# A change to a kernel

A Trainium2 kernel in Tile. Each change is traced through the code before it is run; then its result is given, and at the end why.

## The inputs

The reference program's inputs, by name, type and shape:

~~~text
x: float32 [3125, 64]
src: int32 [100000]
dst: int32 [100000]
edge_attr_128: float32 [100000, 128]
edge_attr_64: float32 [100000, 64]
edge_type_32: int32 [100000]
L0_gnn_relation_weight: float32 [32, 64, 64]
L0_gnn_res_w1: float32 [64, 64]
L0_gnn_res_w2: float32 [64, 64]
L2_gnn_W_f: float32 [256, 64]
L2_gnn_b_f: float32 [64]
L2_gnn_W_s: float32 [256, 64]
L2_gnn_b_s: float32 [64]
L3_gnn_W1l: float32 [64, 320]
L3_gnn_b1l: float32 [320]
L3_gnn_W1r: float32 [64, 320]
L3_gnn_b1r: float32 [320]
L3_gnn_att1: float32 [5, 64]
L3_gnn_bias1: float32 [64]
L3_gnn_W2l: float32 [64, 320]
L3_gnn_b2l: float32 [320]
L3_gnn_W2r: float32 [64, 320]
L3_gnn_b2r: float32 [320]
L3_gnn_att2: float32 [5, 64]
L3_gnn_bias2: float32 [64]
L3_gnn_Wfc: float32 [64, 64]
L3_gnn_bfc: float32 [64]
~~~

## The kernel

This version passes the check below. Parts that the changes do not touch are left out, as marked.

~~~python
from contextlib import ExitStack
from types import SimpleNamespace
import numpy as np
import concourse.bass as bass
import concourse.tile as tile
from concourse import mybir
from concourse.bass import ds
from concourse._compat import with_exitstack
F32 = mybir.dt.float32
I32 = mybir.dt.int32
I16 = mybir.dt.int16
U8 = mybir.dt.uint8
BF = mybir.dt.bfloat16
# ... lines 14 to 16 left out
ET = mybir.EngineType
PSUM = bass.MemoryType.PSUM
DRAM = bass.MemoryType.DRAM
P = 128
D = 64
R = 32
H = 5
T = 4
# ... lines 25 to 29 left out
W = 25
# ... lines 31 to 37 left out
def any_order(ctx: ExitStack, tc: tile.TileContext, a: dict, out: bass.AP):
    nc = tc.nc
    N = out.shape[0]
    NP = a["x"].shape[0]
    NB = NP // P
    NC = a["src"].shape[1]
# ... lines 44 to 76 left out
    with tc.tile_pool(name="prep", bufs=1) as prep, tc.tile_pool(name="prep_ps", bufs=1, space=PSUM) as pps:
# ... lines 78 to 87 left out
        HC = NC // 2
# ... lines 89 to 92 left out
        ends = prep.tile([HC, 2, 2], F32)
        nc.vector.tensor_reduce(ends[:, 0, :], rows, AX.X, OP.min)
        nc.vector.tensor_reduce(ends[:, 1, :], rows, AX.X, OP.max)
        eps_ = pps.tile([P, 2, NC], F32)
        for s in range(2):
            for h in range(2):
                nc.tensor.transpose(eps_[:, s, h * HC:(h + 1) * HC], ends[:, s, h:h + 1].to_broadcast([HC, P]),
# ... lines 100 to 103 left out
        nc.vector.tensor_scalar(lo, pcol, float(P), None, op0=OP.mult)
        hi = prep.tile([P, 1], F32)
        nc.vector.tensor_scalar(hi, lo, float(P), None, op0=OP.add)
# ... lines 107 to 141 left out
        step = prep.tile([P, NB], F32)
# ... lines 143 to 163 left out
    n_items = nc.values_load(total, min_val=1, max_val=NB * NC,
                             skip_runtime_bounds_check_because="every edge ends in a block")
# ... lines 166 to 181 left out
    def ends_of(work, c, b):
# ... lines 183 to 185 left out
        m = work.tile([P, T, P], F32, tag="ends")
# ... lines 187 to 189 left out
    def ends_t_of(work, psum, m, mask):
        pt = psum.tile([P, T, P], F32, tag="pt")
        for t in range(T):
            nc.tensor.transpose(pt[:, t, :], m[:, t, :], ident)
        mt = work.tile([P, T, P], F32, tag="ends_t")
        nc.scalar.activation(mt, pt, AF.Copy)
# ... lines 196 to 198 left out
        nc.scalar.activation(neg, pt, AF.Identity, bias=neg_col, scale=-NEG)
# ... lines 200 to 259 left out
    with tc.tile_pool(name="a0", bufs=1) as a0:
# ... lines 261 to 299 left out
        with tc.tile_pool(name="n0", bufs=1) as work, tc.tile_pool(name="n0w", bufs=3) as roll, \
# ... lines 301 to 312 left out
            for b in range(NB):
                pt = psum.tile([P, P], F32)
                nc.tensor.transpose(pt, hs[:, b].rearrange("p s d -> p (s d)"), ident)
                ht = roll.tile([P, P], F32)
                nc.scalar.activation(ht, pt, AF.Copy)
# ... lines 318 to 421 left out
    with tc.tile_pool(name="a3", bufs=1) as a3:
# ... lines 423 to 463 left out
            with tc.tile_pool(name="w3", bufs=2) as work, tc.tile_pool(name="p3", bufs=1, space=PSUM) as psum:
# ... lines 465 to 512 left out
        with tc.tile_pool(name="n4", bufs=1) as work, tc.tile_pool(name="np4", bufs=2, space=PSUM) as psum:
# ... lines 514 to 521 left out
            full = N // P
            nc.sync.dma_start(out[:full * P].rearrange("(b p) d -> p b d", p=P), x[:, :full, :])
            if N % P:
                nc.sync.dma_start(out[full * P:], x[:N % P, full, :])
def done_after(n, e, b):
    nch = -(-e // (2 * EC)) * 2
    return nch if b * P >= n else min(nch, -(-b * P * e // (n * EC)) + 2)
class Background:
    def __init__(self, lanes=1, rest=0):
        self.tasks, self.lanes, self.rest = [], lanes, rest
    def add(self, *tasks):
        self.tasks += [[task, 0] for task in tasks]
    def add_next(self, *tasks):
        self.tasks[self.lanes:self.lanes] = [[task, 0] for task in tasks]
    def step(self, n=1):
        for _ in range(n):
            for entry in self.tasks[:self.lanes]:
                if entry[1]:
                    entry[1] -= 1
                    continue
                got = next(entry[0], self)
                if got is self:
                    self.tasks.remove(entry)
                elif got:
                    entry[1] = self.rest
class Streams:
    def __init__(self, *streams):
        self.streams = streams
    def step(self, n=1):
        for _ in range(n):
            for stream in self.streams:
                stream.step()
    def finish(self):
        while any(stream.tasks for stream in self.streams):
# ... lines 556 to 569 left out
    nc.vector.tensor_scalar(t.bitcast(I32), v.bitcast(I32), 1, None, op0=OP.arith_shift_right)
# ... lines 571 to 580 left out
def some_blocks(nb, most=6):
    runs, b = [], 0
    while b < nb:
        n = max(1, min(most, (nb - b) // 2))
        runs.append((b, b + n))
        b += n
    return runs
@with_exitstack
def in_order(ctx: ExitStack, tc: tile.TileContext, a: dict, out: bass.AP, s0, stop=None):
    nc = tc.nc
    N = out.shape[0]
    NP = a["x"].shape[0]
    NB = NP // P
    NC = a["src"].shape[1]
    NG = NC // G
    E = s0.E
# ... lines 597 to 599 left out
    RUNS = some_blocks(NB)
# ... lines 601 to 609 left out
    def window_regs(engines, g):
        _, regs = nc.values_load_multi_w_load_instructions(
            s0.win[0:1, g * G:(g + 1) * G], engines=engines, min_val=0, max_val=N - 1,
            skip_runtime_bounds_check_because="every edge ends in a node")
        return regs
    def gather(out_, table, index, c, t):
        if c * EC + t * P < E:
# ... lines 617 to 645 left out
    def finish(v):
        full = N // P
        nc.sync.dma_start(out[:full * P].rearrange("(b p) d -> p b d", p=P), v[:, :full, :])
        if N % P:
            nc.sync.dma_start(out[full * P:], v[:N % P, full, :])
# ... lines 651 to 661 left out
    with tc.tile_pool(name="w0", bufs=2) as work, tc.tile_pool(name="b0", bufs=1) as bgp, \
# ... lines 663 to 665 left out
        bg = Background()
# ... lines 667 to 736 left out
        def sums(p):
            j = p % 2 * 2
            nc.vector.tensor_reduce(grp[p // 2]["att"][:, :, j:j + 2].rearrange("p t j -> p j t"), st[p]["th"], AX.X, OP.add)
        def count_edges(p, jj):
            c = 2 * p + jj
            lo1, hi1 = st[p]["cnt"][jj]
            if c % G == 0:
                grp[p // 2]["ends"] = window_regs([ET.DVE, ET.Activation], p // 2)
            end = grp[p // 2]["ends"][c % G]
# ... lines 746 to 756 left out
        def spread(g):
            rep = work.tile([P, T, G, 32], F32, bufs=1)
            nc.scalar.activation(rep, grp[g]["att"][:, :, :, None].to_broadcast([P, T, G, 32]), AF.Copy)
            grp[g]["rep"] = rep
# ... lines 761 to 774 left out
        def softmax(g):
            s = grp[g]
            res = s["res"]
            pt = work.tile([P, T, P], F32, bufs=1)
            nc.vector.tensor_tensor_reduce(pt.rearrange("p t e -> p (t e)"), s["pl"].rearrange("p t e -> p (t e)"),
                                           s["neg"], 1.0, high, OP.add, OP.min, res[:, D:D + 1])
            nc.scalar.activation(pt, pt, AF.Exp, bias=res[:, D:D + 1], scale=-1.0, accum_out=res[:, D + 1:D + 2])
            s["pt"] = pt
        def turn_back(g):
            pb = psum.tile([P, T, P], F32)
            for t in range(T):
                nc.tensor.transpose(pb[:, t, :], grp[g]["pt"][:, t, :], ident)
            pw = work.tile([P, T, P], F32, bufs=1)
            nc.scalar.activation(pw, pb, AF.Copy)
            grp[g]["pw"] = pw
        def gather_up(g):
            s = grp[g]
            po = psum.tile([P, D], F32, tag="pl")
            for j in range(G):
                gf = s["gs"][j].bitcast(F32)
                for t in range(T):
                    nc.tensor.matmul(po[j * 32:(j + 1) * 32, :], s["pw"][:, t, j * 32:(j + 1) * 32], gf[:, t, 96:],
                                     start=(t == 0), stop=(t == T - 1))
            s["po"] = po
        def put(g):
            s = grp.pop(g)
            nc.vector.tensor_copy(s["res"][:, :D], s["po"])
            ends = window_regs([ET.SP], g)
            for j in range(G):
                nc.sync.dma_start(sums0[j % 2][ds(ends[j], W), :D + 3], s["res"][j * 32:j * 32 + W, :D + 3])
        def finish0(b0, b1):
# ... lines 806 to 840 left out
            for b in range(b0, b1):
                pt = psum.tile([P, P], F32, tag="bg")
                nc.tensor.transpose(pt, hs[:, b - b0].rearrange("p s d -> p (s d)"), ident)
                yield 1
                ht = bgp.tile([P, P], F32)
                nc.scalar.activation(ht, pt, AF.Copy)
                yield 1
                pr = psum.tile([P, 2, D], F32, tag="bg")
# ... lines 849 to 876 left out
        runs = list(RUNS)
        for i in range(NPR + 2):
# ... lines 879 to 881 left out
            if i % 2 == 0 and g >= 0:
                spread(g)
# ... lines 884 to 890 left out
            if i % 2 and g >= 0:
                gather_up(g)
# ... lines 893 to 902 left out
            if i < NPR:
# ... lines 904 to 909 left out
                sums(i)
                st.pop(i)
            bg.step()
            if i % 2 == 0 and g >= 0:
                turn_back(g)
            if i % 2 and g >= 0:
                put(g)
                while runs and (g + 1) * G >= done_after(N, E, runs[0][1]):
                    bg.add(finish0(*runs.pop(0)))
# ... lines 919 to 945 left out
    def stack_steps(psum, vp, i, vt, bufs=1):
        pt = psum.tile([P, 2, P], BF, name="pvt", tag="bg", bufs=bufs)
        for s in range(2):
            nc.tensor.transpose(pt[:, s, :], vp[:, i, 2 * s:2 * s + 2, :].rearrange("p s d -> p (s d)"), ident_b)
        yield 1
        nc.scalar.activation(vt, pt, AF.Copy)
# ... lines 952 to 964 left out
    HC = H * K2
    GW = D + 3 * HC // 2
    HN = H * W
# ... lines 968 to 972 left out
    with tc.tile_pool(name="a1", bufs=1) as a1, tc.tile_pool(name="w1", bufs=3) as work, \
            tc.tile_pool(name="b1", bufs=1) as bgp, tc.tile_pool(name="p1", bufs=1, space=PSUM) as psum, \
# ... lines 975 to 980 left out
        bg = Background(2)
# ... lines 982 to 1051 left out
        def after(k, all_of_it=False):
            if k >= 0:
                behind.append(after_steps(k))
            while behind:
# ... lines 1056 to 1060 left out
        runs = list(RUNS)
        bg.add(weights2())
        for k in range(-5, 4 * NB + 1):
# ... lines 1064 to 1071 left out
            if k > 3 * NB and k - 3 * NB == runs[0][1]:
                bg.add(norm2(*runs.pop(0)))
# ... lines 1074 to 1081 left out
    for layer in (1, 2):
        gat.append(SimpleNamespace(
            table=dram.tile([NP, GW], I32, name=f"table3_{layer}"),
            win=dram.tile([NP * 3, HC // 2], I32, name=f"win3_{layer}"),
            sums=sums3[layer - 1],
# ... lines 1087 to 1154 left out
    with tc.tile_pool(name="w2", bufs=2) as work, tc.tile_pool(name="b2", bufs=1) as bgp, \
# ... lines 1156 to 1165 left out
        ends, starts = Background(), Background()
        bg = Streams(ends, starts)
        for layer in (1, 2):
            starts.add(weights3(bgp, layer))
        def group(g):
            relr = work.tile([P, G * EC], I16)
            nc.sync.dma_start(relr, s0.rel_d[g * G:(g + 1) * G].rearrange("(o j) k -> o (j k)", o=1).to_broadcast([P, G * EC]))
            grp[g] = dict(relr=relr, ends=window_regs([ET.SP], g))
# ... lines 1174 to 1181 left out
        def load(c):
# ... lines 1183 to 1191 left out
            nc.sync.dma_start(xw[:75], win2[ds(grp[g]["ends"][c % G] * 3, 75)])
# ... lines 1193 to 1221 left out
        def gather_up(c):
            g = grp[c // G]
            j = c % G
            if j == 0:
                po = psum.tile([P, D], F32)
                g["po"] = po
            for t in range(T):
                nc.tensor.matmul(g["po"][j * 32:(j + 1) * 32, :], g["m"][:, j, t, :], st[c]["gate"][:, t, :],
                                 start=(t == 0), stop=(t == T - 1))
            st.pop(c)
        def put(g):
            s = grp.pop(g)
            res = work.tile([P, D], F32)
            nc.vector.tensor_copy(res, s["po"])
            for j in range(G):
                nc.sync.dma_start(sums2[j % 2][ds(s["ends"][j], W)], res[j * 32:j * 32 + W])
        def finish2(b0, b1):
            n = b1 - b0
            v = bgp.tile([P, 2, 6, D], F32, name="v")[:, :, :n]
            xb = x[:, b0:b1, :]
            yield from [None] * 12
            for i in range(2):
                nc.sync.dma_start(v[:, i], rows_of(sums2[i], b0, b1))
            yield from [None] * 12
            nc.vector.tensor_tensor(v[:, 0], v[:, 0], v[:, 1], op=OP.add)
            yield
            nc.vector.tensor_tensor(v[:, 0], v[:, 0], xb, op=OP.add)
            yield
            nc.vector.scalar_tensor_tensor(xb, v[:, 0], 0.0, xb, op0=OP.max, op1=OP.add)
            yield
            yield from norm_steps(bgp, x, b0, b1, x)
            if stop != "L2":
                starts.add(pre3(bgp, psum, 1, x, b0, b1))
        AHEAD = 4
        runs = list(RUNS)
        for i in range(-AHEAD, NC + 4):
            at = lambda off: 0 <= i + off < NC
            if at(AHEAD):
                load(i + AHEAD)
            bg.step()
            if at(1):
                if (i + 1) % G == 0:
                    matrices((i + 1) // G)
                product_of(i + 1)
            bg.step()
            if at(-3):
                gather_up(i - 3)
            bg.step()
            if at(0):
                logarithms(i)
            bg.step(2)
            if at(-1):
                gates(i - 1)
            bg.step()
            if at(-2):
                messages(i - 2)
            bg.step()
            if at(-3) and (i - 3) % G == G - 1:
                put((i - 3) // G)
                while runs and i - 2 >= done_after(N, E, runs[0][1]):
                    ends.add(finish2(*runs.pop(0)))
        bg.finish()
    if stop == "L2":
        finish(x)
        return
    K = D + 1
    fcw = weight_tiles(late, D, "fcw")
    def weights_fc(room):
        w2 = loads(room, "fc_w", [P, D], a["fc_w2"])
        b3 = loads(room, "fc_b", [3, D], a["fc_b3"])
        yield from [None] * 8
        yield from weight_steps(room, w2, b3, fcw, D)
    def attend(layer):
        s3 = gat[layer - 1]
        v = x if layer == 1 else hid
        with tc.tile_pool(name="w3", bufs=2) as work, tc.tile_pool(name="b3", bufs=1) as bgp, \
                tc.tile_pool(name="p3", bufs=1, space=PSUM) as psum, tc.manual_schedule():
            wins3 = [work.tile([P, HC // 2], I32, name=f"win{i}", bufs=1) for i in range(5)]
            for xw in wins3:
                nc.vector.memset(xw, 0)
            fifth_far = bgp.tile([P, 1], F32)
            nc.vector.tensor_scalar(fifth_far, fifth, -MASK, None, op0=OP.mult)
            wo = bgp.tile([P, 3, D], F32)
            for i in range(3):
                n = min(P, H * K - i * P)
                nc.sync.dma_start(wo[:n, i, :], a[f"gat_wo{layer}"][i * P:i * P + n])
# ... lines 1308 to 1314 stand in the diff
            def group(g):
                relr = work.tile([P, G * EC], I16)
                nc.sync.dma_start(relr, s0.rel_d[g * G:(g + 1) * G].rearrange("(o j) k -> o (j k)", o=1).to_broadcast([P, G * EC]))
                m3 = work.tile([P, G * EC], BF)
                neg = work.tile([P, G * EC], BF)
                grp[g] = dict(ends=window_regs([ET.SP], g), m3=m3, neg=neg, relr=relr)
            def ends_of(g):
                nc.vector.tensor_scalar(grp[g]["m3"], grp[g]["relr"], third, None, op0=OP.is_equal)
            def others(c):
                s, j = grp[c // G], slice(c % G * EC, (c % G + 1) * EC)
                nc.scalar.activation(s["neg"][:, j], s["relr"][:, j], AF.Abs, scale=MASK, bias=fifth_far)
# ... lines 1326 to 1332 stand in the diff
                nc.sync.dma_start(xw[:75], s3.win[ds(grp[c // G]["ends"][c % G] * 3, 75)])
                st[c] = dict(gx=gx, xw=xw)
            def z(c, half):
                s = st[c]
                pz = psum.tile([P, 2, 512], F32, bufs=2)
                s["pz", half] = pz
                gxb, xwb, j = s["gx"].bitcast(BF), s["xw"].bitcast(BF), c % G
                for tt in range(2):
                    t = half * 2 + tt
                    for k in range(3):
                        nc.tensor.matmul(pz[:, tt, :HC], ident_b, gxb[:, t, 2 * D + k * HC:2 * D + (k + 1) * HC],
                                         start=(k == 0), stop=False)
                    nc.tensor.matmul(pz[:, tt, :HC], grp[c // G]["m3"][:, j * EC + t * P:j * EC + (t + 1) * P], xwb,
# ... lines 1346 to 1352 stand in the diff
            def sums(c, half):
                s = st[c]
                if half == 0:
                    al = work.tile([P, T, H], F32, bufs=3)
                    s["al"] = al
                nc.vector.tensor_reduce(s["al"][:, half * 2:half * 2 + 2, :],
                                        s["zt", half].rearrange("p t (h d) -> p t h d", h=H), AX.X, OP.add)
            def spread(c):
                rep = work.tile([P, T, W, H], F32)
                nc.scalar.activation(rep, st[c]["al"][:, :, None, :].to_broadcast([P, T, W, H]), AF.Copy)
                st[c]["rep"] = rep
            def turn(c):
                pl = psum.tile([HN, T, P], F32)
                for t in range(T):
                    nc.tensor.transpose(pl[:, t, :], st[c]["rep"][:, t].rearrange("p n h -> p (n h)"), ident)
                st[c]["pl"] = pl
# ... lines 1369 to 1375 stand in the diff
                nc.scalar.activation(pt, pt, AF.Exp, bias=res[:, D:D + 1], scale=-1.0, accum_out=res[:, D + 1:D + 2])
                s["res"], s["pt"] = res, pt
            def turn_back(c):
                pb = psum.tile([P, T, HN], F32, name="pb", tag="back")
                for t in range(T):
                    nc.tensor.transpose(pb[:, t, :], st[c]["pt"][:, t, :], ident[:HN, :HN])
                pw = work.tile([P, T, HN], F32)
                nc.scalar.activation(pw, pb, AF.Copy)
                st[c]["pw"] = pw
            def gather_up(c):
                s = st[c]
                po = psum.tile([HN, D], F32, name="po", tag="back")
                gxf = s["gx"].bitcast(F32)
                for t in range(T):
                    nc.tensor.matmul(po, s["pw"][:, t, :], gxf[:, t, :D], start=(t == 0), stop=(t == T - 1))
                s["po"] = po
            def put(c):
                s = st.pop(c)
                nc.scalar.activation(s["res"][:, :D], s["po"], AF.Copy)
                nc.sync.dma_start(s3.sums[c % 2][ds(grp[c // G]["ends"][c % G] * H, HN), :D + 2], s["res"][:, :D + 2])
            def finish3(b0, b1):
                n = b1 - b0
                q = bgp.tile([P, 2, RUN3, H, SW], F32, name="sums")[:, :, :n]
                w = bgp.tile([P, 3, RUN3, H], F32, name="wq")[:, :, :n]
                t = bgp.tile([P, 3, RUN3, H], F32, name="tq")[:, :, :n]
                ag = bgp.tile([P, RUN3, H, K], F32, name="ag")[:, :n]
                yield from [None] * 14
                for i in range(2):
                    nc.sync.dma_start(q[:, i], s3.sums[i][b0 * P * H:b1 * P * H].rearrange("(b p h) d -> p b h d", p=P, h=H))
                yield from [None] * 28
                top = s3.top[:, b0:b1, :]
                big, den, inv = (t[:, i] for i in range(3))
                nc.vector.tensor_tensor(big, q[:, 0, :, :, D], q[:, 1, :, :, D], op=OP.min)
                yield
                nc.vector.tensor_tensor(big, big, top, op=OP.min)
                yield
                nc.vector.tensor_tensor(w[:, 2], big, top, op=OP.subtract)
                for i in range(2):
                    nc.vector.tensor_tensor(w[:, i], big, q[:, i, :, :, D], op=OP.subtract)
                yield 1
                nc.scalar.activation(w, w, AF.Exp)
                yield 1
                for i in range(2):
                    nc.vector.tensor_tensor(t[:, i], w[:, i], q[:, i, :, :, D + 1], op=OP.mult)
                yield
                nc.vector.tensor_tensor(den, t[:, 0], t[:, 1], op=OP.add)
                yield
                nc.vector.tensor_tensor(den, den, w[:, 2], op=OP.add)
                yield
                nc.vector.tensor_scalar(inv, den, 1e-16, None, op0=OP.add)
                yield
                nc.vector.reciprocal(inv, inv)
                yield
                nc.vector.tensor_scalar(inv, inv, 1.0 / H, None, op0=OP.mult)
                yield
                nc.vector.tensor_tensor(ag[:, :, :, D], den, inv, op=OP.mult)
                nc.vector.tensor_tensor(w, w, inv[:, None].to_broadcast([P, 3, n, H]), op=OP.mult)
                yield
                for i in range(n):
                    agi = ag[:, i, :, :D]
                    for h in range(H):
                        nc.scalar.activation(ag[:, i, h, :D], v[:, b0 + i, :], AF.Copy, scale=w[:, 2, i, h:h + 1])
                        yield
                        for k in range(2):
# ... lines 1440 to 1445 stand in the diff
                    flat = ag[:, i].rearrange("p h k -> p (h k)")
                    at = bgp.tile([P, 3, P], F32, name="at")
                    pt = psum.tile([P, 3, P], F32, name="pt", tag="ends")
                    for k in range(3):
                        m = min(P, H * K - k * P)
                        nc.tensor.transpose(pt[:m, k, :], flat[:, k * P:k * P + m], ident)
                    yield 1
                    nc.scalar.activation(at[:, :2], pt[:, :2], AF.Copy)
                    nc.scalar.activation(at[:H * K - 2 * P, 2], pt[:H * K - 2 * P, 2], AF.Copy)
                    yield 1
                    po = psum.tile([P, D], F32, name="po3", tag="ends")
                    for k in range(3):
                        m = min(P, H * K - k * P)
                        nc.tensor.matmul(po, at[:m, k, :], wo[:m, k, :], start=(k == 0), stop=(k == 2))
                    yield 1
                    o = bgp.tile([P, D], F32, name="o")
                    nc.vector.tensor_tensor(o, po, bias, op=OP.add)
                    yield
                    nc.vector.tensor_scalar(hid[:, b0 + i, :], o, 0.0, None, op0=OP.max)
                    yield
                if stop == f"G{layer}":
                    return
                if layer == 1:
                    starts.add(pre3(bgp, psum, 2, hid, b0, b1))
                else:
                    starts.add(last(b0, b1))
            def last(b0, b1):
                n = b1 - b0
                vp = bgp.tile([P, RUN3, 4, D], BF, name="vp")
                r1 = bgp.tile([P, RUN3, D], F32, name="vr1")
                yield from part_steps(vp[:, :n], hid[:, b0:b1, :], r1[:, :n])
                for i in range(n):
                    vt = bgp.tile([P, 2, P], BF, name="vt")
                    yield from stack_steps(psum, vp, i, vt)
                    pf = psum.tile([P, D], F32, name="pf", tag="bg", bufs=1)
                    product(pf, vt, fcw)
                    yield 1
                    nc.vector.tensor_tensor(x[:, b0 + i, :], x[:, b0 + i, :], pf, op=OP.add)
                    yield
                yield from norm_steps(bgp, x, b0, b1, x)
                full = min(b1, N // P)
                if full > b0:
                    nc.sync.dma_start(rows_of(out, b0, full), x[:, b0:full, :])
                if b1 > full:
# ... lines 1490 to 1507 stand in the diff
                bg.step()
                if at(-2):
                    softmax(i - 2)
                bg.step()
                if at(0):
                    sums(i, 0)
                    others(i)
                bg.step(2)
# ... lines 1516 to 1537 stand in the diff
    for layer in (1, 2):
        attend(layer)
        if stop == f"G{layer}":
            finish(hid)
            return
@with_exitstack
def gnn_stack_kernel(ctx: ExitStack, tc: tile.TileContext, a: dict, out: bass.AP, edges, stop=None):
    nc = tc.nc
    N = out.shape[0]
    NP = a["x"].shape[0]
    NB = NP // P
    NC = a["src"].shape[1]
    HC = NC // 2
    const = ctx.enter_context(tc.tile_pool(name="lists", bufs=1))
    dram = ctx.enter_context(tc.tile_pool(name="lists_d", bufs=1, space=DRAM))
    s = SimpleNamespace(E=edges)
    s.rel_d = dram.tile([NC, EC], I16, name="rel_d")
    s.key_d = dram.tile([NC, EC], I16, name="key_d")
    win_d = dram.tile([NC, 1 + T], I32)
    first_d = dram.tile([NC], F32)
    s.table0 = dram.tile([NP * R, RW], I32, name="table0")
    s.sums0 = [dram.tile([NP, SW], F32, name=f"sums0_{i}") for i in range(2)]
    bad_i = const.tile([1, 1], I32)
    pcol_i = const.tile([P, 1], I32)
    nc.gpsimd.iota(pcol_i, pattern=[[0, 1]], base=0, channel_multiplier=1)
    s.iota_i = const.tile([P, P], I16, name="iota_i")
    nc.gpsimd.iota(s.iota_i, pattern=[[1, P]], base=0, channel_multiplier=0)
    s.pcols = const.tile([P, 3], F32, name="pcols")
    nc.vector.tensor_copy(s.pcols[:, 0:1], pcol_i)
    nc.vector.tensor_scalar(s.pcols[:, 1:2], pcol_i, float(P), None, op0=OP.add)
    p32_i = const.tile([P, 1], I32)
    nc.vector.tensor_scalar(p32_i, pcol_i, 31, None, op0=OP.bitwise_and)
    nc.vector.tensor_copy(s.pcols[:, 2:3], p32_i)
    s.ident = const.tile([P, P], F32, name="ident")
    nc.vector.tensor_scalar(s.ident, s.iota_i, s.pcols[:, 0:1], None, op0=OP.is_equal)
    s.ident_b = const.tile([P, P], BF, name="ident_b")
    nc.vector.tensor_scalar(s.ident_b, s.iota_i, s.pcols[:, 0:1], None, op0=OP.is_equal)
    s.minus_b = const.tile([P, P], BF, name="minus_b")
    nc.vector.tensor_scalar(s.minus_b, s.ident, -1.0, None, op0=OP.mult)
    s.iota_b = const.tile([P, P], BF, name="iota_b")
    nc.vector.tensor_copy(s.iota_b, s.iota_i)
    s.iota_w = const.tile([P, W * NB], I16, name="iota_w")
    nc.gpsimd.iota(s.iota_w, pattern=[[1, W * NB]], base=0, channel_multiplier=0)
    s.high = const.tile([P, 1], F32, name="high")
    nc.vector.memset(s.high, HIGH)
    s.x = const.tile([P, NB, D], F32, name="x")
    s.src = const.tile([P, NC, T], I32, name="src")
    s.rel = const.tile([P, NC, T], BF, name="rel")
    s.six = const.tile([P, NC, T], I32, name="six")
    s.lo_key = const.tile([P, NC, T], BF, name="lo_key")
    s.hi_key = const.tile([P, NC, T], F32, name="hi_key")
    s.win = const.tile([1, NC], I32, name="win")
    s.wins = const.tile([1, NC, T], I32, name="wins")
    with ExitStack() as es:
        one = es.enter_context(tc.tile_pool(name="t0", bufs=1))
        psum = es.enter_context(tc.tile_pool(name="t0p", bufs=2, space=PSUM))
        def stacked(src_ap, cols, name, step):
            parts = [one.tile([P, cols], BF, name=f"{name}{i}") for i in range(3)]
            with tc.tile_pool(name=name, bufs=2) as room:
                for c0 in range(0, cols, step):
                    cs = slice(c0, c0 + step)
                    v = room.tile([P, step], F32)
                    nc.sync.dma_start(v, src_ap[:, cs])
                    r1 = room.tile([P, step], F32)
                    split(nc, *(q[:, cs] for q in parts), v, r1)
            return parts
        wh, wm, wlo = stacked(a["rel_w2"], R * D, "wr", 1024)
        w3 = one.tile([P, R * D], BF)
        nc.vector.tensor_copy(w3[:D, :], wh[:D, :])
        nc.vector.tensor_copy(w3[D:, :], wlo[D:, :])
        nc.scalar.dma_start(s.x, a["x"].rearrange("(b p) d -> p b d", p=P))
        xh, xm, xl = stacked(a["xT2"], NP, "xt", 640)
        nc.vector.tensor_copy(xl[D:, :], xh[D:, :])
        nc.vector.tensor_copy(xh[D:, :], xm[D:, :])
        rows = es.enter_context(tc.tile_pool(name="t0w", bufs=2))
        for b in range(NB):
            row = rows.tile([P, R, RW], I32)
            row_b = row.bitcast(BF)
            nc.vector.tensor_copy(row.bitcast(F32)[:, :, 96:], s.x[:, b, None, :].to_broadcast([P, R, D]))
            ps = psum.tile([P, R, D], F32)
# ... lines 1618 to 1627 left out
        prep = es.enter_context(tc.tile_pool(name="order", bufs=1))
# ... lines 1629 to 1717 left out
def lay_out(inputs):
# ... lines 1719 to 1752 left out
    for b in range(1, npad // P):
        least[done_after(n, e, b)] = b * P
# ... lines 1755 to 1791 left out
~~~

## The check

Each version is built for the chip and then run in the instruction-level simulator with its race detector on. The run must end, and the outputs must be finite and agree with the reference within bounds. A version can fail by a data race, a semaphore race, a deadlock, NaN or inf, wrong values, a read of memory that it has not written, or a refusal by the build. The simulator fills memory that was never written with NaN and refuses most reads of bytes that still belong to an earlier tile. Tile gives a tile its slot at its first write; tiles of one tag take their slots in the order in which the code first writes them, while other ready work may be reordered; a deadlock over slots is found when the kernel is built. The race detector takes semaphore waits and drains, with what follows from them, as order. Queue order serves between TensorE's matmuls and transposes, except in the row-tile case below; on another engine it does not order a compute instruction's write after an earlier compute instruction's read, whatever the distance. It also counts as data races, when nothing orders them, two engines on one PSUM bank and 32-partition quadrant, reads included; two matmuls from different row tiles of one tiling mode into one bank and quadrant; and two Pool instructions in which different Q7 cores both read or both write the same 16 partitions, the cores being counted from each operand's start partition. A wait on an engine's compute instruction covers its earlier compute instructions. Most reads of SBUF or PSUM bytes last written under another tensor's name are refused, padding included.

## Change 1, to the kernel above

~~~diff
--- before.py
+++ after.py
@@ -1308,7 +1308,7 @@
             bias = bgp.tile([P, D], F32)
             nc.sync.dma_start(bias, a[f"gat_bias{layer}"].to_broadcast([P, D]))
             st, grp = {}, {}
-            ends, starts = Background(rest=2), Background(rest=2)
+            ends, starts = Background(rest=3), Background(rest=3)
             bg = Streams(ends, starts)
             if layer == 1:
                 starts.add(weights_fc(bgp))
@@ -1326,7 +1326,7 @@
             def load(c):
                 if c % G == 0:
                     group(c // G)
-                gx = work.tile([P, T, GW], I32, bufs=7)
+                gx = work.tile([P, T, GW], I32, bufs=8)
                 for t in range(T):
                     gather(gx[:, t, :], s3.table, src, c, t)
                 xw = wins3[c % len(wins3)]
@@ -1346,7 +1346,7 @@
                                      start=False, stop=True)
             def logits(c, half):
                 s = st[c]
-                zt = work.tile([P, 2, HC], F32)
+                zt = work.tile([P, 2, HC], F32, bufs=3)
                 nc.vector.scalar_tensor_tensor(zt, s["pz", half][:, :, :HC], 0.0, s3.att8[:, None, :].to_broadcast([P, 2, HC]),
                                                op0=OP.max, op1=OP.mult)
                 s["zt", half] = zt
@@ -1369,7 +1369,7 @@
             def softmax(c):
                 s, j = st[c], c % G
                 res = work.tile([HN, SW], F32, bufs=6)
-                pt = work.tile([HN, T, P], F32)
+                pt = work.tile([HN, T, P], F32, bufs=3)
                 nc.vector.tensor_tensor_reduce(pt.rearrange("p t e -> p (t e)"), s["pl"].rearrange("p t e -> p (t e)"),
                                                grp[c // G]["neg"][:HN, j * EC:(j + 1) * EC], 1.0, high[:HN], OP.add, OP.min,
                                                res[:, D:D + 1])
@@ -1440,6 +1440,7 @@
                             nc.scalar.activation(q[:, k, i, h, :D], q[:, k, i, h, :D], AF.Copy, scale=w[:, k, i, h:h + 1])
                             yield
                     yield 1
+                    yield 1
                     for k in range(2):
                         nc.vector.tensor_tensor(agi, agi, q[:, k, i, :, :D], op=OP.add)
                         yield k
@@ -1490,18 +1491,21 @@
                     nc.sync.dma_start(out[full * P:], x[:N - full * P, full, :])
             AHEAD = 3
             runs = some_blocks(NB, RUN3)
-            for i in range(-AHEAD, NC + 3):
+            for i in range(-AHEAD, NC + 4):
                 at = lambda off: 0 <= i + off < NC
                 if at(AHEAD):
                     load(i + AHEAD)
                 if at(0):
                     logits(i, 0)
+                if at(-1):
+                    sums(i - 1, 1)
+                    spread(i - 1)
                 bg.step()
                 if at(0):
                     z(i, 1)
                 bg.step(2)
-                if at(-3):
-                    gather_up(i - 3)
+                if at(-4):
+                    gather_up(i - 4)
                 bg.step()
                 if at(2) and (i + 2) % G == 0:
                     ends_of((i + 2) // G)
@@ -1516,22 +1520,18 @@
                 if at(1):
                     z(i + 1, 0)
                 bg.step()
+                if at(-4):
+                    put(i - 4)
+                bg.step()
                 if at(-3):
-                    put(i - 3)
-                bg.step()
+                    turn_back(i - 3)
                 if at(-1):
                     turn(i - 1)
                 bg.step()
                 if at(0):
                     logits(i, 1)
-                bg.step(2)
-                if at(-2):
-                    turn_back(i - 2)
-                bg.step()
-                if at(0):
-                    sums(i, 1)
-                    spread(i)
-                while runs and i - 2 >= done_after(N, E, runs[0][1]):
+                bg.step(3)
+                while runs and i - 3 >= done_after(N, E, runs[0][1]):
                     ends.add(finish3(*runs.pop(0)))
             bg.finish()
     RUN3 = 3
~~~

### Trace

**Step 1. Hunks in order.**
- 1308: `rest=2` becomes `rest=3` in both Background objects; only the pacing of generators changes.
- 1326: `gx` goes from 7 to 8 slots (SBUF, pool w3).
- 1346: `zt` goes from w3's default of 2 slots to 3.
- 1369: softmax's `pt` in w3 goes from 2 slots to 3.
- 1440: one more `yield 1` in finish3, between ScalarE scaling of `q` and the VectorE add.
- 1490: the loop ends at `NC + 4`; `sums(i - 1, 1)` and `spread(i - 1)` move to the top of the next trip; gather_up takes `i - 4`.
- 1516: `put(i - 4)`, then `turn_back(i - 3)` before `turn(i - 1)`; steps regrouped; finish3 gate `i - 3`. Touches PSUM tags `pl`, `back`, and tiles `rep`, `al`, `pw`, `res`.

**Step 2. Pacing.** Does `rest=3` change what a generator does? In Background.step, `entry[1]` counts skipped steps and `next` is called afterwards, so a larger rest only delays. Within a stream with one lane the sequence of a generator is unchanged. The extra `yield 1` sits between two complete statements and touches no tile. finish() loops while any stream has tasks, so a rest drains. Steps per trip after logits(i,1): formerly 2 + 1, now 3; the others stay. Only interleaving differs, and `bgp` tiles in `ends` belong to one generator at a time.

**Step 3. gx slots.** Trip i=4 runs `load(7)` first, then `gather_up(0)`. At load(7), chunks 0 to 7 are live: `gx` of 0 is still to be read by gather_up(0), later in the code. That is 8 tiles, and `bufs=8`. With 7, the first write of chunk 7 would wait on a reader that comes after it. At i=5 load(8) takes chunk 0's slot, and gather_up(0) is already issued. put pops `st` after gather_up and does not touch gx. Eight exactly suffice. Inside gather, what is done when `c * EC + t * P < E` fails is left out; the change does not alter which tile it is given.

**Step 4. Windows.** `wins3` has 5 tiles, rewritten by load(i+3). Readers are z(i,1) and z(i+1,0), which do not move. At trip i the load writes slot (i+3)%5, last read by z(i-2,1) in trip i-2, earlier in code. Unaffected.

**Step 5. zt.** Trip 0: logits(0,0) takes zt A, sums(0,0) reads it, logits(0,1) takes B. Trip 1: logits(1,0) takes C; B is still unread; then `sums(0, 1)` reads B. Then sums(1,0) reads C, and logits(1,1) takes A. At most two are live, three are there. The key `s["zt", half]` for chunk i-1 was set in the previous trip. Last: i=NC runs sums(NC-1,1), with no logits(NC,0), since at(0) is false. Closed by `zt` of 3.

**Step 6. al, rep and pl.** Is `al` of i-1 alive when `sums(i, 0)` takes a new one? spread(i-1) has been issued at the top of the trip, and 3 slots exist. Both halves of al are written (sums(c,0) in trip c, sums(c,1) in trip c+1) before spread reads them.

`rep` of i-1 is written at the top of trip i by ScalarE and read by turn(i-1) late in trip i; two slots hold it. Does turn overwrite a `pl` not yet read? `pl` is one bank (4·128·4 = 2048 B), one slot. In trip i softmax(i-2) reads pl(i-2) before turn(i-1) writes pl(i-1). First: i=1 turn(0), i=2 softmax(0), then turn(1). Good, and the engine crossing is a tracked dependency.

**Step 7. The `back` bank.** pb needs 4·125·4 = 2000 B and po 256 B, both one slot under `tag="back"`. Trip 4: gather_up(0) writes po(0); put(0) reads po(0); turn_back(1) writes pb(1), and ScalarE copies it to pw(1). Trip 5: gather_up(1) writes po(1) after the copy. Had turn_back come between gather_up and put, the single slot would be asked for before its reader; the new text has `put(i - 4)` first. First trips: i=3 turn_back(0) only, i=4 gather_up(0). Last: i=NC+2 turn_back(NC-1), i=NC+3 gather_up and put(NC-1). The range reaches NC+3. No cycle.

**Step 8. pt, pw, res.** pt(c) is written in trip c+2 and read by turn_back(c) in trip c+3. When softmax(i-2) writes, pt(i-3) is unread: two live, three slots. pw(c) is written in trip c+3 and read in c+4; the next write, turn_back(c+1), follows gather_up(c). res(c) lives from c+2 to c+4: three of six.

**Step 9. Group tiles and registers.** The `relr[j * 32...` scheme with 32-row strips in 128 partitions elsewhere gives G=4. `neg` of group g is last read by softmax(4g+3) in trip 4g+5; group g+2's neg is first written in trip 4g+8. m3 and relr readers do not move. The SP registers `ends` are now read by put(4g+3) in trip 4g+7 instead of 4g+6; group g+2 loads in trip 4g+5 and g+3 in 4g+9. So three groups overlap before and after, with no larger peak.

**Step 10. The finish gate.** Before: puts through i-3 had been issued, a count of i-2, compared with `i - 2`. Now puts through i-4, a count of i-3, compared with `i - 3`. At i=NC+3 the count is NC, and done_after is at most nch, so the runs are exhausted. Reads of `s3.sums` thus follow the necessary puts in code, and the DRAM tile's dependencies order the data.

**Step 11. Space and legality.** Growth: gx one slot of T·GW·4; with K2 left out, pz's 512 columns bound HC, for GW up to about 832 and 13 KiB; a HC near 320 gives about 8.7 KB. zt adds 2·HC·4, about 2.5 KB, pt 2 KiB. That is about 13 KB. The w3 pool comes to about 120 KB at that HC; the remaining pools are partly unseen, so the total cannot be formed against about 208 KiB. PSUM is not grown: pz 4 banks, pl 1, back 1, ends 1, bg 1 make 8, which the Trainium skill gives as the whole per partition. No new operand kinds arise: GpSimd touches no PSUM, transposes keep their shapes.

**Step 12. Forecast.** Every shift of a stage is matched by a buffer count, the loop bound and the gate. The riskiest new access is gather_up(i-4) reading gx after load(i+3), closed by `bufs=8`; next is turn_back(i-3) on the one `back` slot, closed by put(i-4) standing before it. What remains is unseen SBUF space. A pass is expected.

Verdict before the run: it passes the check (chance of passing: 90 in 100).

### Result

The version passed the check.

## Why change 1 passed

A near version deadlocked:

~~~text
DeadlockException: Deadlock detected!
Tile pb_35717 (needed by I-35718, InstMatmult from kernel.py::1381) is waiting for a slot of tag 'back' of pool 'p3' (bufs=1); all of that tag's slots are held by po_35712.
Tile gx_35827 (needed by I-35830, InstDMACopy from kernel.py::617) is waiting for a slot of tag 'gx' (without tag= or offset=, a tile's tag is its name) of pool 'w3' (bufs=8); all of that tag's slots are held by gx_35422, gx_35445, gx_35473, gx_35527, gx_35574, gx_35626, gx_35684, gx_35762.
If the tiles on a line above must be live at the same time, raise bufs= for their tag or give some of them another tag.
  line 1788, in kernel: with tile.TileContext(nc) as tc:
~~~

From that version to this one:

~~~diff
--- before.py
+++ after.py
@@ -1511,6 +1511,4 @@
                     ends_of((i + 2) // G)
                 bg.step()
-                if at(-3):
-                    turn_back(i - 3)
                 if at(-2):
                     softmax(i - 2)
@@ -1526,4 +1524,6 @@
                     put(i - 4)
                 bg.step()
+                if at(-3):
+                    turn_back(i - 3)
                 if at(-1):
                     turn(i - 1)
~~~

The place most easily broken is the single slot of tag `back`: pool p3 has `bufs=1`, and both `pb` in turn_back and `po` in gather_up carry `tag="back"`. `po(i-4)` is written by gather_up(i - 4) and released only after put(i - 4) copies `s["po"]` out. In the passing version turn_back(i - 3) stands after that put, so at trip 4 the order is po(0) written, put(0) reads it, pb(1) takes the slot, and pw(1) is copied before po(1) is written in trip 5.

The near version has turn_back before `softmax(i - 2)`, after gather_up but ahead of put. There pb must be first written while the `po` in the slot still has its reader later in the code. The message says exactly this: `pb_35717` waits for tag 'back', held by `po_35712`. Its second line, `gx_35827` waiting with eight slots held, is likely a consequence: the gather_up matmuls that would free a gx slot are queued behind the blocked pb. It does not show that eight is too few, since the passing version has `bufs=8` too.

The rule is Tile's: tiles of one tag are first written in code order, and a slot is freed only after its readers. It comes from the check's text and the message.

On a chip. No chip run of this version is shown, and a pass in the simulator leaves that open.

The trace in hindsight. Step 7 decided it: it named the one-slot `back` tag and said "Had turn_back come between gather_up and put, the single slot would be asked for before its reader", which is the near version's fault. Step 12 ranked gx first and this second; both hold.

One false quote, step 9: "The `relr[j * 32...` scheme". No such line is printed; relr is sliced by `c % G * EC`, and `j * 32` indexes `po` and `res` in other stages. Its G = 4 and trip numbers recount correctly.

Step 11 guessed HC near 320 because K2 is left out. The pass settles its open doubt, that the SBUF space suffices. The eight gx slots of step 3 are confirmed for this order.

To carry over. When a software-pipelined stage is moved in a Tile loop, list the tiles that share its tag and check that each one's last reader stands before the next one's first write in the code, as many tiles back as the tag has slots, or at least is not queued behind that write.
